# A change to a kernel

A Trainium2 kernel in raw Bass. Each change is traced through the code before it is run; then its result is given, and at the end why.

## The inputs

The reference program's inputs, by name, type and shape:

~~~text
x: float32 [32, 128, 128]
ctx_1024: float32 [32, 128, 128]
mask_BxS2_if1: int32 [32, 128]
mask_BxS2_ik1: int32 [32, 128]
L0_xattn_W0: float32 [128, 128]
L0_xattn_W1: float32 [128, 128]
L0_ffn_router_w: float32 [8, 128]
L0_ffn_w1: float32 [8, 512, 128]
L0_ffn_b1: float32 [8, 512]
L0_ffn_w2: float32 [8, 128, 512]
L0_ffn_b2: float32 [8, 128]
L1_xattn_Wq: float32 [128, 128]
L1_xattn_bq: float32 [128]
L1_xattn_Wk: float32 [128, 128]
L1_xattn_bk: float32 [128]
L1_xattn_Wv: float32 [128, 128]
L1_xattn_bv: float32 [128]
L1_xattn_Wp: float32 [128, 128]
L1_xattn_bp: float32 [128]
L1_ffn_router_w: float32 [8, 128]
L1_ffn_router_b: float32 [8]
L1_ffn_W: float32 [8, 128, 256]
L1_ffn_V: float32 [8, 128, 256]
L1_ffn_W_out: float32 [8, 256, 128]
L2_xattn_ln1_w: float32 [128]
L2_xattn_ln1_b: float32 [128]
L2_xattn_ln2_w: float32 [128]
L2_xattn_ln2_b: float32 [128]
L2_xattn_Wq: float32 [128, 1024]
L2_xattn_Wkv: float32 [128, 2048]
L2_xattn_Wo: float32 [1024, 128]
L2_ffn_gate_w: float32 [128, 8]
L2_ffn_gate_up_w: float32 [8, 128, 512]
L2_ffn_down_w: float32 [8, 256, 128]
L3_xattn_Wq_w: float32 [128, 128]
L3_xattn_Wq_b: float32 [128]
L3_xattn_Wk_w: float32 [128, 128]
L3_xattn_Wk_b: float32 [128]
L3_ffn_gate_w: float32 [128, 8]
L3_ffn_w1: float32 [8, 128, 512]
L3_ffn_b1: float32 [8, 512]
L3_ffn_w2: float32 [8, 512, 128]
L3_ffn_b2: float32 [8, 128]
~~~

## The kernel

This version passes the check below. Parts that the changes do not touch are left out, as marked.

~~~python
from contextlib import ExitStack
import concourse.bass as bass
from concourse import mybir
import numpy as np
ALU = mybir.AluOpType
ACT = mybir.ActivationFunctionType
AX = mybir.AxisListType
F32 = mybir.dt.float32
BF16 = mybir.dt.bfloat16
I32 = mybir.dt.int32
U32 = mybir.dt.uint32
F32R = mybir.dt.float32r
P = 128
B = 32
G = 4
NG = B // G
E = 8
H1 = 512
# ... lines 19 to 21 left out
FAR = 1.0e6
CAPACITY = 256
RSQRT_SEED = 1597463007.0
# ... lines 25 to 32 stand in the diff
    BIAS_AT[_n] = (_at, _w)
    _at += _w
BIAS_WIDTH = _at
ROUTER_B_AT = BIAS_WIDTH
BIAS_TOTAL = BIAS_WIDTH + P
# ... lines 38 to 40 left out
        self.counter, self.seen = counter, 0
# ... lines 42 to 49 left out
        self.counter.value = self.base + turns * len(self.names)
class Chain:
    def __init__(self, eng):
        self.eng = eng
    def link(self, ins=None):
        self.eng.drain()
class Counter:
    def __init__(self, sem):
        self.sem, self.value = sem, 0
# ... lines 59 to 69 left out
def build(nc, A, out):
    with ExitStack() as top:
        names = set()
        def sb_in(ctx, name, shape, dt=F32):
            while name in names:
                name += "_"
            names.add(name)
            return ctx.enter_context(nc.sbuf_tensor(name, shape, dt))
        def sb(name, shape, dt=F32):
            return sb_in(top, name, shape, dt)
        def counter(name):
            return Counter(top.enter_context(nc.semaphore(name)))
        ps = top.enter_context(nc.psum_tensor("psum_banks", [P, 8, 512], F32))
        bank = [ps[:, i, :] for i in range(8)]
        X = sb("x_rows", [P, B, P])
        XN = sb("normed_rows", [P, B, P])
# ... lines 86 to 95 stand in the diff
        iota8 = sb("iota8", [P, E])
# ... lines 97 to 103 stand in the diff
        LG = sb("logits", [P, B, E])
        POS = sb("slots", [P, 2, B], U32)
        SOURCE = sb("source_rows", [P, TILES_TOP2], U32)
        WT = sb("mix_weights", [P, 2, B])
        tile_expert = sb("tile_expert", [1, TILES_TOP2], I32)
        iota_tile = sb("iota_tile", [P, TILES_TOP2])
        iota_slot = sb("iota_slot", [P, P])
# ... lines 111 to 113 left out
        ys = nc.dram_tensor("expert_rows", [TILES_TOP2 * P, P], F32).ap()
        bias_dram = nc.dram_tensor("bias_split", [3, BIAS_TOTAL], BF16).ap()
# ... lines 116 to 130 left out
        pe_done = counter("pe_done")
        act_done = counter("act_done")
# ... lines 133 to 135 left out
        rows_loaded = counter("rows_loaded")
# ... lines 137 to 141 left out
        rows_here = counter("rows_here")
        sorted_in = [counter(f"sorted_in{i}") for i in range(4)]
# ... lines 144 to 155 stand in the diff
        weights_a = counter("weights_a")
        weights_b = counter("weights_b")
# ... lines 158 to 162 left out
        def group(t, g):
            return t[:, bass.ds(g * G, G), :]
# ... lines 165 to 170 stand in the diff
        def group_rows(name, i, w):
            at = (i * W + w) * G
            return A[name][at:at + G].rearrange("t p d -> p t d")
        with ExitStack() as ph:
# ... lines 175 to 182 left out
            def _(pool):
                for c in stream_counters:
                    pool.drain().then_inc(c[3].sem, 1)
                pool.memset(ident[:, :], 0.0).then_inc(pool_done.sem, 1)
# ... lines 187 to 205 left out
            def _(dve):
                for c in stream_counters:
                    dve.drain().then_inc(c[2].sem, 1)
# ... lines 209 to 211 left out
            def _(pe):
                for c in stream_counters:
                    pe.drain().then_inc(c[0].sem, 1)
            @block.scalar
            def _(act):
                for c in stream_counters:
                    act.drain().then_inc(c[1].sem, 1)
                for w in range(W):
                    act.dma_start(group(CT, w), group_rows("ctx_1024", 0, w)).then_inc(ctx_loaded[w].sem, 16)
                act.dma_start(wsmall[:, 0, :], A["L0_xattn_W0"]).then_inc(first_weights.sem, 16)
                act.dma_start(wsmall[:, 1, :], A["L0_xattn_W1"]).then_inc(first_weights.sem, 16)
        dve_done.value, pool_done.value = 1, 4
# ... lines 224 to 226 left out
        def load_the_rest(sp, bsp, mbf, mraw):
            def load(dst, src, by_element=False, c=loaded):
                sp.dma_start(dst, src, allow_slow_non_contiguous=by_element).then_inc(c.sem, 16)
                c.value += 16
# ... lines 231 to 235 left out
            for name, width in BIAS_PARTS:
                at = BIAS_AT[name][0] // P
                src = A[name] if len(A[name].shape) == 1 else A[name].rearrange("e f -> (e f)")
                load(braw[:, at:at + width // P], src.rearrange("(p c) -> p c", p=P), c=split_raw)
# ... lines 240 to 246 stand in the diff
                load(wraw[:, i, :], A[name])
            load(router[:, 1, :], A["L1_ffn_router_w"].rearrange("e h -> h e"), True)
            load(router[:, 2, :], A["L2_ffn_gate_w"])
            load(router[:, 3, :], A["L3_ffn_gate_w"])
            for i, name in enumerate(("L3_xattn_Wq_b", "L3_xattn_Wk_b", "L2_xattn_ln1_w", "L2_xattn_ln1_b",
                                      "L2_xattn_ln2_w", "L2_xattn_ln2_b")):
                load(cols[:, i:i + 1], A[name].rearrange("(p a) -> p a", a=1))
            sp.wait_ge(bias_split_made.sem, 3)
            for k in range(3):
                for name, width in BIAS_PARTS + [("router_b", P)]:
                    at = BIAS_AT.get(name, (ROUTER_B_AT,))[0]
                    sp.dma_start(bias_dram[k, at:at + width].rearrange("(p c) -> p c", p=P),
                                 bsp[:, k, at // P:(at + width) // P]).then_inc(bias_stored.sem, 16)
            sp.wait_ge(masks_split_made.sem, 1)
# ... lines 261 to 272 stand in the diff
            bits = work[:, 2, :].bitcast(I32)
            ch.link(dve.tensor_scalar(sq, var, EPS, None, ALU.add))
            dve.tensor_scalar(half, sq, -0.5, None, ALU.mult)
            ch.link(dve.tensor_scalar(bits, sq.bitcast(I32), 1, None, ALU.logical_shift_right))
            ch.link(dve.tensor_scalar(rstd.bitcast(I32), bits, -1.0, RSQRT_SEED, ALU.mult, ALU.add))
            for _ in range(3):
                ch.link(dve.tensor_tensor(sq, rstd, rstd, ALU.mult))
                ch.link(dve.tensor_tensor(sq, sq, half, ALU.mult))
                ch.link(dve.scalar_tensor_tensor(rstd, sq, 1.5, rstd, ALU.add, ALU.mult))
        def norm_all(dve, ch, st, src, dst, signal, free=None, here=None):
# ... lines 283 to 309 left out
        def combine(dve, ch, g, slots):
            for k in range(slots):
                for j in range(G):
                    t = g * G + j
                    xt = flat(X[:, bass.ds(t, 1), :])
# ... lines 315 to 360 left out
        def tail_act(act, g, i, S, tl, turn_bank):
            act.wait_ge(S.pe.sem, S.PE.at(i, "turn_tail"))
            act.copy(flat(tl["turned"][:, :, :]), turn_bank[:, :]).then_inc(S.act.sem, S.ACT.tick("tail_turned"))
# ... lines 364 to 380 left out
        def attention_0():
            with ExitStack() as ph:
# ... lines 383 to 476 left out
                def _(act):
                    def body(w, i, S, t):
                        g, A_, B_ = i * W + w, t["A"], t["B"]
                        act.wait_ge(S.pe.sem, S.PE.at(i, "turn_ctx"))
                        act.copy(flat(group(CTT, g)), A_[:, :]).then_inc(S.act.sem, S.ACT.tick("ctx_turned"))
# ... lines 482 to 484 left out
                        act.copy(t["keys"][:, 1, :], A_[:, :]).then_inc(S.act.sem, S.ACT.tick("keys_kept"))
                        yield
                        for h in range(2):
                            act.wait_ge(S.pe.sem, S.PE.at(i, f"turn_u{h}"))
                            act.copy(flat(t["uT"][:, :, :]), B_[:, :]).then_inc(S.act.sem, S.ACT.tick(f"u_turned{h}"))
# ... lines 490 to 496 left out
                            act.copy(flat(t["probsT"]), B_[:, :]).then_inc(S.act.sem, S.ACT.tick(f"p_turned{h}"))
# ... lines 498 to 502 left out
                def _(dve):
                    ch = Chain(dve)
                    def body(w, i, S, t):
                        g, A_ = i * W + w, t["A"]
                        for h in range(2):
# ... lines 508 to 516 left out
                            for j in range(G):
                                dst, add = (t["u"][:, j, :], t["u"][:, j, :]) if h == 0 else (x_tile(g)(j), t["xu"][:, j, :])
# ... lines 519 to 529 left out
                        tail_norms(dve, ch, i, SS, st, T)
                        weave(tail_dve(dve, ch, i * W + w, i, SS[w], T[w]["tl"], T[w]["A"]) for w in range(W))
# ... lines 532 to 537 stand in the diff
                oh = sb_in(ph, "one_hot", [P, 2, B, E])
                ohb = sb_in(ph, "one_hot_bf", [P, B, E], BF16)
# ... lines 540 to 572 left out
                def _(pool):
                    def eight(i, s, first):
                        pool.wait_ge(tiles_marked.sem, i + (marked0 + 1))
                        pool.tensor_tensor(hot_tile[:, s, :, :], hot_tile[:, s, :, :].bitcast(F32),
                                           pair_row[:, :, :].rearrange("p b k -> p (b k)")[:, bass.ds(i * EIGHT, EIGHT)].unsqueeze(2).to_broadcast([P, EIGHT, n_tiles]),
                                           ALU.mult).then_inc(pairs_made.sem, 1)
                    eights(pool, eight)
                dv, pv, av = dve_done.value, pe_done.value, act_done.value
                @block.vector
                def _(dve):
# ... lines 583 to 595 left out
                    if top == 2:
                        dve.tensor_tensor(ohb[:, :, :], oh[:, 0, :, :], oh[:, 1, :, :], ALU.add).then_inc(dve_done.sem, 1)
                        dve.tensor_tensor(expo[:, :, 0], MX[:, :, 1], MX[:, :, 0], ALU.subtract).then_inc(dve_done.sem, 1)
                    else:
                        dve.tensor_copy(ohb[:, :, :], oh[:, 0, :, :]).then_inc(dve_done.sem, 1)
                        dve.tensor_tensor(expo[:, :, :], LG[:, :, :], MX[:, :, 0:1].to_broadcast([P, B, E]), ALU.subtract).then_inc(dve_done.sem, 1)
                    dve.wait_ge(pe_done.sem, pv + 1)
# ... lines 603 to 637 left out
                    ch.link(dve.scalar_tensor_tensor(slot_row[:, :], slot_tile[:, :], -float(P), slots, ALU.mult, ALU.add))
                    eights(dve, eight)
                    if not capacity:
                        ch.link(dve.tensor_tensor(tcmp[:, 0:n_tiles, :], iota_tile[0:1, 0:n_tiles].unsqueeze(2).to_broadcast([1, n_tiles, E]),
# ... lines 642 to 648 stand in the diff
                    if top == 2:
                        ch.link(dve.tensor_scalar(tmp[:, :, 0], expo[:, :, 1], 1.0, None, ALU.add))
                        ch.link(dve.reciprocal(WT[:, 0, :], tmp[:, :, 0]))
                        ch.link(dve.tensor_tensor(WT[:, 1, :], WT[:, 0, :], expo[:, :, 1], ALU.mult))
                        if capacity:
                            dve.tensor_tensor(WT[:, :, :], WT[:, :, :], keep[:, :, :], ALU.mult)
                    else:
                        ch.link(dve.tensor_reduce(tmp[:, :, 0], expo[:, :, :], AX.X, ALU.add))
                        dve.reciprocal(WT[:, 0, :], tmp[:, :, 0])
                @block.scalar
                def _(act):
                    act.wait_ge(dve_done.sem, dv + 2)
                    if top == 2:
                        act.activation(expo[:, :, 1], expo[:, :, 0], ACT.Exp).then_inc(act_done.sem, 1)
# ... lines 663 to 673 stand in the diff
                    pe.matmul(bank[0][:, 0:B * E], tri[:, :], ohb[:, :, :].rearrange("p b e -> p (b e)"), start=True, stop=True)
# ... lines 675 to 689 stand in the diff
                            ins = pe.matmul(bank[7][:, 0:n_tiles], hot_row[:, s, r, :], hot_tile[:, s, r, :], start=first and s == 0 and r == 0, stop=True, skip_group_check=True)
                        ins.then_inc(pairs_summed.sem, 1)
# ... lines 692 to 699 stand in the diff
        def experts(layer):
# ... lines 701 to 721 stand in the diff
                        for u in range(UNROLL):
                            step(q * UNROLL + (2 + u), (2 + u) % UNROLL)
                    for k in range(n_tiles - 2, n_tiles + 1):
                        step(k, k % UNROLL)
                def exists(j):
# ... lines 727 to 739 stand in the diff
                        if j >= 4:
                            pool.wait_ge(rows_turned.sem, j + (rows_turned.value - 3))
# ... lines 742 to 752 stand in the diff
                                pe.wait_ge(sorted_in[u].sem, sorted_in[u].value + 16 * (j // 4 + 1))
# ... lines 754 to 862 stand in the diff
        def gather_group(pool, g, top):
            for t in range(g * G, (g + 1) * G):
                for k in range(top):
                    dst = (XN, Y1)[k]
                    pool.indirect_dma_start(dst[:, t, :], None, ys, bass.IndirectOffsetOnAxis(ap=POS[:, k, t:t + 1], axis=0)).then_inc(gathered[g % 2].sem, 16)
# ... lines 868 to 872 left out
                c.value += 16 * G * top * NG // 2
            rows_here.value += NG
# ... lines 875 to 881 stand in the diff
                        (W2[:, 0:E * 256].rearrange("p (c d) -> p c d", d=P), A["L1_ffn_W_out"].rearrange("e (c p) d -> p (e c) d", p=P))]
            elif layer == 2:
# ... lines 884 to 890 stand in the diff
            done.value += 16 * len(srcs)
        def combine_and_store(top):
            with nc.Block() as block:
# ... lines 894 to 904 left out
                def _(sp):
                    with sp.Fori(0, NG) as g:
                        sp.wait_ge(combined.sem, g + 1)
                        sp.dma_start(out[bass.ds(g * G, G), :, :].rearrange("t p d -> p t d"), group(X, g)).then_inc(stored.sem, 16)
# ... lines 909 to 918 left out
        def attention_1(top_before):
            with ExitStack() as ph:
# ... lines 921 to 946 left out
                def _(dve):
# ... lines 948 to 952 left out
                    def soft_heads(i, S, t, src, name, at):
                        dst, red = t[name], t["red"]
                        dve.wait_ge(S.pe.sem, S.PE.at(i, name))
                        ch.link(dve.tensor_reduce(red[:, at, :], heads(src), AX.X, ALU.max))
                        dve.tensor_tensor(heads(dst), heads(src), wide(red[:, at, :]), ALU.subtract).then_inc(S.dve.sem, S.DVE.tick(f"{name}_less"))
# ... lines 958 to 961 left out
                        dve.tensor_tensor(heads(dst), heads(dst), wide(red[:, at + 1, :]), ALU.mult).then_inc(S.dve.sem, S.DVE.tick(f"{name}_soft"))
                        yield
                    def body(w, i, S, t):
# ... lines 965 to 968 left out
                        dve.tensor_tensor(t["kvm"][:, :, P:VX], B_[:, 0:G].unsqueeze(2).to_broadcast([P, G, 16]),
                                          blocks[:, P:VX].unsqueeze(1).to_broadcast([P, G, 16]), ALU.mult).then_inc(S.dve.sem, S.DVE.tick("kv_masked"))
# ... lines 971 to 975 left out
                        dve.tensor_tensor(o, o, t["q"], ALU.add).then_inc(S.dve.sem, S.DVE.tick("o"))
# ... lines 977 to 992 left out
                def _(act):
                    def body(w, i, S, t):
                        g, A_, B_ = i * W + w, t["A"], t["B"]
                        def keep(step, name, dst):
                            act.wait_ge(S.pe.sem, S.PE.at(i, step))
                            act.copy(flat(t[dst][:, :, :]), B_[:, :]).then_inc(S.act.sem, S.ACT.tick(name))
# ... lines 999 to 1017 left out
                def _(pe):
# ... lines 1019 to 1025 left out
                    def body(w, i, S, t):
# ... lines 1027 to 1029 left out
                        biased(A_, 1, t["ctx"], wsmall[:, 3, :]).then_inc(S.pe.sem, S.PE.tick("k"))
                        biased(B_, 2, t["ctx"], wsmall[:, 4, :]).then_inc(S.pe.sem, S.PE.tick("v"))
# ... lines 1032 to 1037 left out
                        biased(A_, 0, t["uT"], wsmall[:, 2, :]).then_inc(S.pe.sem, S.PE.tick("q"))
# ... lines 1039 to 1057 left out
                        yield
                        pe.wait_ge(S.act.sem, S.ACT.at(i, "o_turned"))
# ... lines 1060 to 1072 stand in the diff
                T = [{"u": sb_in(ph, "u_rows2", [P, G, P]), "c": sb_in(ph, "ctx_normed", [P, G, P]),
                      "A": bank[2 * w], "B": bank[2 * w + 1]} for w in range(W)]
# ... lines 1075 to 1098 left out
                def _(pe):
                    def body(w, i, S, t):
                        for src, b_, step, normed in (("c", t["A"], "turn_c", "c"), ("u", t["B"], "turn_l", "l")):
                            pe.wait_ge(S.dve.sem, S.DVE.at(i, normed))
                            pe.wait_ge(S.act.sem, turn_before(S.ACT, i))
                            turn_group(pe, b_, tile_in(t[src])).then_inc(S.pe.sem, S.PE.tick(step))
# ... lines 1105 to 1108 left out
                def _(act):
                    def body(w, i, S, t):
                        for b_, dst, step, kept, at in ((t["A"], 0, "turn_c", "c_kept", 2), (t["B"], P, "turn_l", "l_kept", 4)):
                            act.wait_ge(S.pe.sem, S.PE.at(i, step))
                            act.activation(KVT[:, bass.ds((i * W + w) * G, G), dst:dst + P], b_[:, :].rearrange("p (j d) -> p j d", d=P), ACT.Identity, scale=cols[:, at:at + 1],
                                           bias=cols[:, at + 1:at + 2]).then_inc(S.act.sem, S.ACT.tick(kept))
# ... lines 1115 to 1119 left out
        def attention_2():
            with ExitStack() as ph:
                wqk = carve(SETA2, 2048, [P, HEADS, P])
                wvo = carve(flat(Y1[:, :, :]), 2048, [P, HEADS, P])
                raw = {"q_k_v": flat(Y1[:, 0:24, :]), "o": flat(XN[:, 24:32, :])}
# ... lines 1125 to 1135 left out
                with nc.Block() as block:
                    p0, a0 = pe_done.value, act_done.value
                    @block.sync
                    def _(sp):
                        sp.dma_start(raw["q_k_v"][:, 0:INNER], A["L2_xattn_Wq"]).then_inc(weights_x.sem, 16)
                        sp.dma_start(raw["q_k_v"][:, INNER:3 * INNER], A["L2_xattn_Wkv"]).then_inc(weights_x.sem, 16)
                        sp.dma_start(raw["o"].rearrange("p (c d) -> p c d", d=P), A["L2_xattn_Wo"].rearrange("(c p) d -> p c d", p=P)).then_inc(weights_x.sem, 16)
                    @block.tensor
                    def _(pe):
                        pe.wait_ge(weights_x.sem, 48)
                        for k in range(6):
                            for c in range(4):
                                ins = pe.transpose(bank[k][:, c * P:(c + 1) * P], raw["q_k_v"][:, (4 * k + c) * P:(4 * k + c + 1) * P], ident[:, :])
                            ins.then_inc(pe_done.sem, 1)
                        pe.wait_ge(act_done.sem, a0 + 6)
                        for k in range(8):
# ... lines 1152 to 1158 left out
                            ins.then_inc(pe_done.sem, 1)
                    @block.scalar
                    def _(act):
                        for k in range(6):
                            act.wait_ge(pe_done.sem, p0 + k + 1)
                            act.copy(turned[:, k * 512:(k + 1) * 512], bank[k][:, :]).then_inc(act_done.sem, 1)
                        for k in range(8):
                            act.wait_ge(pe_done.sem, p0 + 6 + k + 1)
                            dst = (wqk if k < 4 else wvo)[:, :, :].rearrange("p (q i r) d -> p q i r d", q=2, r=2)[:, k % 4 // 2, :, k % 2, :]
# ... lines 1168 to 1179 left out
                PARTS = ((0, 0), (0, 1), (1, 0))
# ... lines 1181 to 1202 left out
                def _(pool):
                    def copy(b, s):
                        y = flat(KVT[:, bass.ds(b, 1), :])
                        pool.tensor_copy(yparts[:, 2 * s, :], y)
                        pool.tensor_copy(flat(ycopy[:, :, :]), y)
                        pool.drain()
                        pool.tensor_tensor(yparts[:, 2 * s + 1, :], y, yparts[:, 2 * s, :].bitcast(F32), ALU.subtract).then_inc(pool_done.sem, 1)
# ... lines 1210 to 1216 left out
                def pe_step(pe, b, s, u, m):
                    par = u % 2
                    b2, u2 = batch_unit(b, u, 2)
# ... lines 1220 to 1275 left out
                def act_step(act, b, s, u, m):
# ... lines 1277 to 1290 left out
                    if there(m + 2):
                        act.wait_ge(dve_done.sem, at(D, m, "max"))
                        for h in range(4):
                            ins = act.activation(probs[:, par, h, :], bank[S_BANKS[par] + h // 2][:, (h % 2) * 256:(h % 2 + 1) * 256], ACT.Exp,
                                                 bias=nmax[:, par, h:h + 1], accum_out=sums[:, par, h:h + 1])
                    signal(act, ACs, act_done, "exp", ins)
                    keep(m - 1, "mixed", Z_BANK, flat(mixed[:, (u + 1) % 2, :, :]), "mixed_kept")
                def add_rows(dve, b, m):
                    dve.wait_ge(pe_done.sem, at(PEs, m - 1, "out"))
                    xt = flat(X[:, bass.ds(b - 1, 1), :])
# ... lines 1301 to 1366 left out
        def attention_3(top_before):
            SCALE = float(P) ** -0.5
            with ExitStack() as ph:
# ... lines 1370 to 1445 left out
                def _(dve):
                    ch = Chain(dve)
                    def body(w, i, S, t):
# ... lines 1449 to 1457 left out
                        for j in range(G):
                            xt = x_tile(g)(j)
# ... lines 1460 to 1502 left out
~~~

## The check

Each version is built for the chip and then run in the instruction-level simulator with its race detector on. The run must end, and the outputs must be finite and agree with the reference within bounds. A version can fail by a data race, a semaphore race, a deadlock, NaN or inf, wrong values, a read of memory that it has not written, or a refusal by the build. The simulator fills memory that was never written with NaN and refuses most reads of bytes that still belong to an earlier tile. The race detector takes semaphore waits and drains, with what follows from them, as order. Queue order serves between TensorE's matmuls and transposes, except in the row-tile case below; on another engine it does not order a compute instruction's write after an earlier compute instruction's read, whatever the distance. It also counts as data races, when nothing orders them, two engines on one PSUM bank and 32-partition quadrant, reads included; two matmuls from different row tiles of one tiling mode into one bank and quadrant; and two Pool instructions in which different Q7 cores both read or both write the same 16 partitions, the cores being counted from each operand's start partition. A wait on an engine's compute instruction covers its earlier compute instructions. Most reads of SBUF or PSUM bytes last written under another tensor's name are refused, padding included.

## Change 1, to the kernel above

~~~diff
--- before.py
+++ after.py
@@ -25,8 +25,8 @@
 TILES_TOP2 = (2 * B * P + E * (P - 1)) // P + 1
 TILES_TOP1 = (B * P + E * (P - 1)) // P + 1
 TILES_CAP = E * CAPACITY // P
-BIAS_PARTS = [("L0_ffn_b1", E * H1), ("L3_ffn_b1", E * H1), ("L0_ffn_b2", E * P), ("L3_ffn_b2", E * P),
-              ("L1_xattn_bq", P), ("L1_xattn_bk", P), ("L1_xattn_bv", P), ("L1_xattn_bp", P)]
+HB = H1 + H1 // P
+BIAS_PARTS = [("L1_xattn_bq", P), ("L1_xattn_bk", P), ("L1_xattn_bv", P), ("L1_xattn_bp", P)]
 BIAS_AT = {}
 _at = 0
 for _n, _w in BIAS_PARTS:
@@ -86,10 +86,10 @@
         Y1 = sb("gathered_rows", [P, B, P])
         CT = sb("ctx_rows", [P, B, P])
         CTT = sb("ctx_turned", [P, B, P])
-        SETA1 = sb("expert_w1_a", [P, E * H1])
+        SETA1 = sb("expert_w1_a", [P, E * HB])
         SETA2 = sb("expert_w2_a", [P, E * H1])
-        SETB = sb("expert_w_b", [P, 2 * E * H1])
-        SETB1, SETB2 = SETB[:, 0:E * H1], SETB[:, E * H1:2 * E * H1]
+        SETB = sb("expert_w_b", [P, E * HB + E * H1])
+        SETB1, SETB2 = SETB[:, 0:E * HB], SETB[:, E * HB:E * HB + E * H1]
         ident = sb("ident", [P, P])
         tri = sb("tri", [P, P], BF16)
         ones = sb("ones", [P, P], BF16)
@@ -97,7 +97,8 @@
         blocks = sb("head_blocks", [P, P + 16])
         wsmall = sb("wsmall", [P, 8, P])
         router = sb("router", [P, 4, E])
-        rows3 = sb("bias_rows", [3, 2 * E * P + 4 * P + P], BF16)
+        rows3 = sb("bias_rows", [3, 4 * P + P], BF16)
+        late_b1 = sb("expert_b1_late", [P, E * H1 // P])
         cols = sb("bias_cols", [P, 6])
         MX = sb("top_logits", [P, B, E])
         IX = sb("top_experts", [P, B, E])
@@ -144,12 +145,12 @@
         expert_out = [counter(f"expert_out{i}") for i in range(4)]
         rows_turned = counter("rows_turned")
         hidden_made = counter("hidden_made")
-        hidden_turned = counter("hidden_turned")
         expert_made = counter("expert_made")
         rows_turned_kept = counter("rows_turned_kept")
         gates_kept = counter("gates_kept")
+        weights_placed = counter("weights_placed")
+        b2_loaded = counter("b2_loaded")
         hidden_kept = counter("hidden_kept")
-        hidden_turned_kept = counter("hidden_turned_kept")
         expert_kept = counter("expert_kept")
         combined = counter("combined")
         stored = counter("stored")
@@ -165,6 +166,7 @@
         def flat(ap):
             return ap.rearrange("p a d -> p (a d)")
         wraw = Y1[:, 0:6, :]
+        b1raw = flat(Y1[0:2 * E * H1 // P, 6:7, :])
         NBC = BIAS_TOTAL // P
         braw = sb("bias_raw", [P, NBC])
         mask_i = flat(XN[0:1, :, :]).bitcast(I32)
@@ -240,7 +242,10 @@
             load(braw[0:E, NBC - 1:NBC], A["L1_ffn_router_b"].rearrange("(e a) -> e a", a=1), c=split_raw)
             for m, name in enumerate(("mask_BxS2_if1", "mask_BxS2_ik1")):
                 load(mraw[:, m, :], A[name].rearrange("b (q c) -> (b q) c", c=B), c=split_raw)
-            sp.dma_start(SETB1[:, :].rearrange("p (c h) -> p c h", h=P), A["L0_ffn_w1"].rearrange("e (c p) h -> p (e c) h", p=P)).then_inc(weights_b.sem, 16)
+            for i, name in enumerate(("L0_ffn_b1", "L3_ffn_b1")):
+                n = E * H1 // P
+                load(b1raw[i * n:(i + 1) * n, :], A[name].rearrange("e (c f) -> (e c) f", f=P))
+            sp.dma_start(SETB1[:, 0:E * H1].rearrange("p (c h) -> p c h", h=P), A["L0_ffn_w1"].rearrange("e (c p) h -> p (e c) h", p=P)).then_inc(weights_b.sem, 16)
             sp.dma_start(SETB2[:, :].rearrange("p (e f) -> p e f", e=E), A["L0_ffn_w2"].rearrange("e h f -> h e f")).then_inc(weights_b.sem, 16)
             for i, name in enumerate(("L1_xattn_Wq", "L1_xattn_Wk", "L1_xattn_Wv", "L1_xattn_Wp",
                                       "L3_xattn_Wq_w", "L3_xattn_Wk_w")):
@@ -261,12 +266,10 @@
             sp.dma_start(mask_dram[1, :].rearrange("(p c) -> p c", p=P), mbf[:, 1, :]).then_inc(bias_stored.sem, 16)
             bias_stored.value = 16 * (3 * (len(BIAS_PARTS) + 1) + 1)
             sp.wait_ge(bias_stored.sem, bias_stored.value)
-            at = BIAS_AT["L0_ffn_b2"][0]
-            sp.dma_start(rows3[:, :], bias_dram[:, at:at + 2 * E * P + 5 * P]).then_inc(rows_loaded.sem, 16)
+            sp.dma_start(rows3[:, :], bias_dram[:, :]).then_inc(rows_loaded.sem, 16)
             sp.wait_ge(loaded.sem, loaded.value)
         rows_loaded.value, weights_b.value = 16, 32
-        R_B2 = {"L0": 0, "L3": E * P}
-        R_SMALL = 2 * E * P
+        R_SMALL = 0
         R_ROUTER = R_SMALL + 4 * P
         def norm_scales(ch, dve, var, rstd, work):
             half, sq = work[:, 0, :], work[:, 1, :]
@@ -532,6 +535,7 @@
                 close_streams(SS, ctx=True)
         attention_0()
         EIGHT = 8
+        TURNED = 19
         def route(layer, top, capacity):
             n_tiles = {0: TILES_TOP2, 1: TILES_CAP, 2: TILES_TOP2, 3: TILES_TOP1}[layer]
             with ExitStack() as ph:
@@ -642,7 +646,7 @@
                                                   small[0:1, 1, :].unsqueeze(1).to_broadcast([1, n_tiles, E]), ALU.is_ge))
                         ch.link(dve.tensor_reduce(tsum[:, 0:n_tiles], tcmp[:, 0:n_tiles, :], AX.X, ALU.add))
                         dve.tensor_scalar(tile_expert[:, 0:n_tiles], tsum[:, 0:n_tiles], float(E - 1), None, ALU.min)
-                    dve.wait_ge(pe_done.sem, pv + 2 + (18 if layer == 0 else 0))
+                    dve.wait_ge(pe_done.sem, pv + 2 + (TURNED if layer == 0 else 0))
                     dve.tensor_copy(SOURCE[:, 0:n_tiles], bank[7][:, 0:n_tiles])
                     dve.wait_ge(act_done.sem, av + 1)
                     ch.link()
@@ -663,11 +667,17 @@
                     else:
                         act.activation(expo[:, :, :], expo[:, :, :], ACT.Exp).then_inc(act_done.sem, 1)
                     if layer == 0:
-                        for i in range(18):
+                        for i in range(TURNED):
                             act.wait_ge(pe_done.sem, pv + 2 + i)
-                            n = 256 if i == 17 else 512
-                            dst = (SETA1, SETA2, flat(wsmall[:, 2:8, :]))[i // 8]
-                            act.copy(dst[:, (i % 8) * 512:(i % 8) * 512 + n], bank[2 + i % 6][:, 0:n]).then_inc(act_done.sem, 1)
+                            if i == 18:
+                                n = E * H1 // P
+                                act.copy(SETA1[:, :].rearrange("p (e f) -> p e f", f=HB)[:, :, H1:HB],
+                                         bank[2 + i % 6][:, 0:n].rearrange("p (e c) -> p e c", e=E))
+                                act.copy(late_b1[:, :], bank[2 + i % 6][:, n:2 * n]).then_inc(act_done.sem, 1)
+                            else:
+                                n, step = 256 if i == 17 else 512, HB if i < 8 else 512
+                                dst = (SETA1, SETA2, flat(wsmall[:, 2:8, :]))[i // 8]
+                                act.copy(dst[:, (i % 8) * step:(i % 8) * step + n], bank[2 + i % 6][:, 0:n]).then_inc(act_done.sem, 1)
                 @block.tensor
                 def _(pe):
                     pe.wait_ge(dve_done.sem, dv + 1)
@@ -675,15 +685,19 @@
                     pe.matmul(bank[1][:, 0:B * E], ones[:, :], ohb[:, :, :].rearrange("p b e -> p (b e)"), start=True, stop=True).then_inc(pe_done.sem, 1)
                     if layer == 0:
                         pe.wait_ge(weights_b.sem, weights_b.value)
-                        for i in range(18):
+                        for i in range(TURNED):
                             if i >= 6:
                                 pe.wait_ge(act_done.sem, av + 2 + i - 6)
-                            raw = (SETB1, SETB2, flat(wraw[:, :, :]))[i // 8]
-                            for j in range(2 if i == 17 else 4):
-                                c = (i % 8) * 4 + j
-                                ins = pe.transpose(bank[2 + i % 6][:, j * P:(j + 1) * P], raw[:, c * P:(c + 1) * P], ident[:, :])
+                            if i == 18:
+                                n = 2 * E * H1 // P
+                                ins = pe.transpose(bank[2 + i % 6][:, 0:n], b1raw[:, :], ident[0:n, 0:n])
+                            else:
+                                raw = (SETB1, SETB2, flat(wraw[:, :, :]))[i // 8]
+                                for j in range(2 if i == 17 else 4):
+                                    c = (i % 8) * 4 + j
+                                    ins = pe.transpose(bank[2 + i % 6][:, j * P:(j + 1) * P], raw[:, c * P:(c + 1) * P], ident[:, :])
                             ins.then_inc(pe_done.sem, 1)
-                        pe.wait_ge(act_done.sem, av + 2 + 17)
+                        pe.wait_ge(act_done.sem, av + 2 + TURNED - 1)
                     def eight(i, s, first):
                         pe.wait_ge(pairs_made.sem, i + (pairs0 + 1))
                         for r in range(EIGHT):
@@ -692,8 +706,8 @@
                     eights(pe, eight)
                     pe.drain().then_inc(pe_done.sem, 1)
             dve_done.value += 2
-            pe_done.value += 2 + (18 if layer == 0 else 0)
-            act_done.value += 1 + (18 if layer == 0 else 0)
+            pe_done.value += 2 + (TURNED if layer == 0 else 0)
+            act_done.value += 1 + (TURNED if layer == 0 else 0)
             rows_stored.value += 16
             for c in (tiles_marked, pairs_made, pairs_summed):
                 c.value += PAIRS // EIGHT
@@ -701,21 +715,29 @@
             n_tiles = {0: TILES_TOP2, 1: TILES_CAP, 2: TILES_TOP2, 3: TILES_TOP1}[layer]
             W1, W2 = (SETA1, SETA2) if layer in (0, 2) else (SETB1, SETB2)
             gated = layer in (1, 2)
+            fixed = layer == 1
             NC = 2 if gated else 4
+            WIDE = H1 if gated else HB
+            PARTS = 2
             UNROLL = 4
             with ExitStack() as ph:
                 xr = sb_in(ph, "tile_rows", [P, 4, P])
                 xt = sb_in(ph, "tile_turned", [P, 2, P])
-                hid = sb_in(ph, "hidden", [P, 2, NC * P])
-                gat = sb_in(ph, "gate", [P, 2, 256])
-                hidT = sb_in(ph, "hidden_turned_sb", [P, 2, NC * P])
+                w1 = sb_in(ph, "tile_w1", [P, UNROLL, WIDE])
+                gat = sb_in(ph, "gate", [P, 2, 2 * P])
+                hidT = sb_in(ph, "hidden", [P, 2, NC * P])
                 yo = sb_in(ph, "expert_rows_sb", [P, 4, P])
-                b1 = sb_in(ph, "expert_b1", [3, E * H1], BF16)
-                b1_here = rows_loaded.value + 16
+                b2 = sb_in(ph, "expert_b2", [P, E * P])
                 block = ph.enter_context(nc.Block())
+                b2_here = b2_loaded.value + 16
+                weights_here = {0: None, 1: weights_b, 2: weights_a, 3: weights_b}[layer]
                 def tile_of(rows, j):
                     return rows.rearrange("(t p) d -> t p d", p=P)[bass.ds(j, 1), :, :].rearrange("a p d -> (a p) d")
                 def run(eng, step):
+                    if fixed:
+                        for k in range(-2, n_tiles + 1):
+                            step(k, k % UNROLL)
+                        return
                     for k in range(-2, 2):
                         step(k, k % UNROLL)
                     with eng.Fori(0, (n_tiles - 4) // UNROLL) as q:
@@ -727,13 +749,30 @@
                     return not isinstance(j, int) or 0 <= j < n_tiles
                 def beyond(j, n):
                     return not isinstance(j, int) or j >= n
+                def hidden_bank(s, half):
+                    return bank[2 + 2 * (s % 2) + half]
+                def expert_of(eng, j):
+                    if fixed:
+                        return j // 2
+                    return eng.value_load(tile_expert[0:1, bass.ds(j, 1)], min_val=0, max_val=E - 1)
                 @block.sync
                 def _(sp):
                     if not gated:
-                        at, width = BIAS_AT[f"L{layer}_ffn_b1"]
-                        sp.dma_start(b1[:, :], bias_dram[:, at:at + width]).then_inc(rows_loaded.sem, 16)
+                        sp.dma_start(b2[:, :], A[f"L{layer}_ffn_b2"].rearrange("(o e) f -> o (e f)", o=1).to_broadcast([P, E * P])).then_inc(b2_loaded.sem, 16)
                     if layer in (0, 2):
                         load_expert_weights(sp, layer + 1)
+                    def store(j, s):
+                        sp.wait_ge(expert_kept.sem, j + (expert_kept.value + 1))
+                        sp.dma_start(tile_of(ys, j), yo[:, s, :]).then_inc(expert_out[s].sem, 16)
+                    if fixed:
+                        for j in range(n_tiles):
+                            store(j, j % UNROLL)
+                    else:
+                        with sp.Fori(0, n_tiles // UNROLL) as q:
+                            for u in range(UNROLL):
+                                store(q * UNROLL + u, u)
+                    for s in range(4):
+                        sp.wait_ge(expert_out[s].sem, expert_out[s].value + 16 * (n_tiles // 4))
                 @block.gpsimd
                 def _(pool):
                     for j in range(n_tiles):
@@ -742,11 +781,8 @@
                         pool.indirect_dma_start(xr[:, j % 4, :], None, xn, bass.IndirectOffsetOnAxis(ap=SOURCE[:, j:j + 1], axis=0)).then_inc(sorted_in[j % 4].sem, 16)
                 @block.tensor
                 def _(pe):
-                    if not gated:
-                        pe.wait_ge(rows_loaded.sem, b1_here)
-                    if layer:
-                        done = weights_a if layer == 2 else weights_b
-                        pe.wait_ge(done.sem, done.value)
+                    if weights_here:
+                        pe.wait_ge(weights_here.sem, weights_here.value)
                     def turn_rows(j, u):
                         if exists(j):
                             if isinstance(j, int):
@@ -754,109 +790,98 @@
                             else:
                                 pe.wait_ge(sorted_in[u].sem, (j - u) * 4 + (sorted_in[u].value + 16))
                             pe.transpose(bank[u % 2][:, 0:P], xr[:, u, :], ident[:, :]).then_inc(rows_turned.sem, 1)
-                    def expert_of(j):
-                        if layer == 1 or not exists(j):
-                            return None
-                        return pe.value_load(tile_expert[0:1, bass.ds(j, 1)], min_val=0, max_val=E - 1)
-                    def hidden(j, u, e):
+                    def hidden(j, u):
                         if exists(j):
-                            if layer == 1:
-                                off = (j // 2) * H1 if isinstance(j, int) else (j - u % 2) * (H1 // 2)
-                            else:
-                                off = e * H1
                             pe.wait_ge(rows_turned_kept.sem, j + (rows_turned_kept.value + 1))
-                            out_ = bank[2 + u % 2]
-                            ins = pe.matmul(out_[:, :], xt[:, u % 2, :], W1[:, bass.ds(off, H1)], start=True, stop=gated)
-                            if not gated:
-                                ins = pe.matmul(out_[:, :], ones[0:3, :], b1[:, bass.ds(off, H1)], start=False, stop=True)
-                            ins.then_inc(hidden_made.sem, 1)
-                    def turn_hidden(j, u):
+                            if not fixed:
+                                pe.wait_ge(weights_placed.sem, j + (weights_placed.value + 1))
+                            for n in range(4):
+                                c = (n + 2) % 4 if fixed else n
+                                w = W1[:, (j // 2) * H1 + c * P:(j // 2) * H1 + (c + 1) * P] if fixed else w1[:, u, c * P:(c + 1) * P]
+                                ins = pe.matmul(hidden_bank(u, n // 2)[:, n % 2 * P:(n % 2 + 1) * P], w, xt[:, u % 2, :], start=True, stop=True)
+                                if n % 2:
+                                    ins.then_inc(hidden_made.sem, 1)
+                    def rows_out(j, u):
                         if exists(j):
+                            off = expert_of(pe, j) * (NC * P)
                             pe.wait_ge(hidden_kept.sem, j + (hidden_kept.value + 1))
-                            for c in range(NC):
-                                ins = pe.transpose(bank[4 + u % 2][:, c * P:(c + 1) * P], hid[:, u % 2, c * P:(c + 1) * P], ident[:, :])
-                            ins.then_inc(hidden_turned.sem, 1)
-                    def rows_out(j, u, e):
-                        if exists(j):
-                            if layer == 1:
-                                off = (j // 2) * NC * P if isinstance(j, int) else (j - u % 2) * (NC * P // 2)
-                            else:
-                                off = e * (NC * P)
-                            pe.wait_ge(hidden_turned_kept.sem, j + (hidden_turned_kept.value + 1))
                             if beyond(j, 2):
                                 pe.wait_ge(expert_kept.sem, j + (expert_kept.value - 1))
                             out_ = bank[6 + u % 2]
                             for c in range(NC):
                                 ins = pe.matmul(out_[:, 0:P], hidT[:, u % 2, c * P:(c + 1) * P], W2[:, bass.ds(off + c * P, P)],
-                                                start=(c == 0), stop=(gated and c == NC - 1))
-                            if not gated:
-                                ins = pe.matmul(out_[:, 0:P], ones[0:3, :], rows3[:, bass.ds(e * P + R_B2[f"L{layer}"], P)], start=False, stop=True)
+                                                start=(c == 0), stop=(c == NC - 1))
                             ins.then_inc(expert_made.sem, 1)
                     def step(k, u):
-                        if u == 2:
-                            known.clear()
                         turn_rows(k + 2, (u + 2) % 4)
-                        hidden(k + 1, (u + 1) % 4, known[(u + 1) % 4] if (u + 1) % 4 in known else expert_of(k + 1))
-                        if u in (2, 3):
-                            known[(u + 3) % 4] = expert_of(k - 1)
-                        if u != 1:
-                            known[(u + 2) % 4] = expert_of(k + 2)
-                        turn_hidden(k, u)
-                        rows_out(k - 1, (u + 3) % 4, known[(u + 3) % 4] if (u + 3) % 4 in known else expert_of(k - 1))
-                    known = {}
+                        hidden(k + 1, (u + 1) % 4)
+                        rows_out(k, u)
                     run(pe, step)
+                def slot_is_free(eng, j, s):
+                    if isinstance(j, int):
+                        if j >= 4:
+                            eng.wait_ge(expert_out[s].sem, expert_out[s].value + 16 * (j // 4))
+                    else:
+                        eng.wait_ge(expert_out[s].sem, (j - s) * 4 + expert_out[s].value)
                 @block.scalar
                 def _(act):
-                    def store(j, s):
+                    def step(k, u):
+                        j, s = k + 1, (u + 1) % 4
                         if exists(j):
-                            act.wait_ge(expert_kept.sem, j + (expert_kept.value + 1))
-                            act.dma_start(tile_of(ys, j), yo[:, s, :]).then_inc(expert_out[s].sem, 16)
-                    def step(k, u):
-                        store(k - 2, (u + 2) % 4)
-                        j, s = k + 1, (u + 1) % 2
-                        if exists(j):
-                            act.wait_ge(hidden_made.sem, j + (hidden_made.value + 1))
                             if gated:
-                                half = 256 if layer == 1 else 0
-                                act.activation(gat[:, s, :], bank[2 + s][:, half:half + 256], ACT.Silu).then_inc(gates_kept.sem, 1)
+                                act.wait_ge(hidden_made.sem, j * PARTS + (hidden_made.value + 1))
+                                act.activation(gat[:, s % 2, :], hidden_bank(s, 0)[:, 0:2 * P], ACT.Silu).then_inc(gates_kept.sem, 1)
                             else:
-                                act.activation(hid[:, s, :], bank[2 + s][:, :], ACT.Gelu).then_inc(hidden_kept.sem, 1)
+                                for c in range(NC):
+                                    if c % 2 == 0:
+                                        act.wait_ge(hidden_made.sem, j * PARTS + (hidden_made.value + 1 + c // 2))
+                                    ins = act.activation(hidT[:, s % 2, c * P:(c + 1) * P], hidden_bank(s, c // 2)[:, c % 2 * P:(c % 2 + 1) * P], ACT.Gelu, bias=w1[:, s, H1 + c:H1 + c + 1])
+                                ins.then_inc(hidden_kept.sem, 1)
+                        j, s = k - 1, (u + 3) % 4
+                        if gated and exists(j):
+                            act.wait_ge(expert_made.sem, j + (expert_made.value + 1))
+                            slot_is_free(act, j, s)
+                            act.copy(yo[:, s, :], bank[6 + s % 2][:, 0:P]).then_inc(expert_kept.sem, 1)
                     run(act, step)
-                    store(n_tiles - 1, 3)
-                    for s in range(4):
-                        act.wait_ge(expert_out[s].sem, expert_out[s].value + 16 * (n_tiles // 4))
                 @block.vector
                 def _(dve):
+                    if weights_here:
+                        dve.wait_ge(weights_here.sem, weights_here.value)
+                    if layer == 3:
+                        dve.tensor_copy(W1[:, :].rearrange("p (e f) -> p e f", f=HB)[:, :, H1:HB], late_b1[:, :].rearrange("p (e c) -> p e c", e=E))
+                        dve.drain()
+                    if not gated:
+                        dve.wait_ge(b2_loaded.sem, b2_here)
                     def step(k, u):
-                        j, s = k + 2, u % 2
+                        j, s = k - 1, (u + 3) % 4
+                        if not gated and exists(j):
+                            off = expert_of(dve, j) * P
+                            dve.wait_ge(expert_made.sem, j + (expert_made.value + 1))
+                            slot_is_free(dve, j, s)
+                            dve.tensor_tensor(yo[:, s, :], bank[6 + s % 2][:, 0:P], b2[:, bass.ds(off, P)], ALU.add).then_inc(expert_kept.sem, 1)
+                        j, s = k + 2, (u + 2) % 4
                         if exists(j):
+                            if not fixed:
+                                off = expert_of(dve, j) * WIDE
                             dve.wait_ge(rows_turned.sem, j + (rows_turned.value + 1))
-                            dve.tensor_copy(xt[:, s, :], bank[s][:, 0:P]).then_inc(rows_turned_kept.sem, 1)
+                            dve.tensor_copy(xt[:, s % 2, :], bank[s % 2][:, 0:P]).then_inc(rows_turned_kept.sem, 1)
+                            if not fixed:
+                                dve.tensor_copy(w1[:, s, :], W1[:, bass.ds(off, WIDE)]).then_inc(weights_placed.sem, 1)
                         j, s = k + 1, (u + 1) % 2
                         if gated and exists(j):
                             dve.wait_ge(gates_kept.sem, j + (gates_kept.value + 1))
-                            half = 0 if layer == 1 else 256
-                            dve.tensor_tensor(hid[:, s, :], bank[2 + s][:, half:half + 256], gat[:, s, :], ALU.mult).then_inc(hidden_kept.sem, 1)
-                        j, s = k, u % 2
-                        if exists(j):
-                            dve.wait_ge(hidden_turned.sem, j + (hidden_turned.value + 1))
-                            dve.tensor_copy(hidT[:, s, :], bank[4 + s][:, 0:NC * P]).then_inc(hidden_turned_kept.sem, 1)
-                        j, s = k - 1, (u + 3) % 4
-                        if exists(j):
-                            dve.wait_ge(expert_made.sem, j + (expert_made.value + 1))
-                            if isinstance(j, int):
-                                if j >= 4:
-                                    dve.wait_ge(expert_out[s].sem, expert_out[s].value + 16 * (j // 4))
-                            else:
-                                dve.wait_ge(expert_out[s].sem, (j - s) * 4 + expert_out[s].value)
-                            dve.tensor_copy(yo[:, s, :], bank[6 + s % 2][:, 0:P]).then_inc(expert_kept.sem, 1)
+                            dve.wait_ge(hidden_made.sem, j * PARTS + (hidden_made.value + 2))
+                            dve.tensor_tensor(hidT[:, s, :], hidden_bank(s, 1)[:, 0:2 * P], gat[:, s, :], ALU.mult).then_inc(hidden_kept.sem, 1)
                     run(dve, step)
-            for c in (rows_turned, hidden_made, hidden_turned, expert_made, rows_turned_kept, hidden_kept, hidden_turned_kept, expert_kept):
+            for c in (rows_turned, expert_made, rows_turned_kept, hidden_kept, expert_kept):
                 c.value += n_tiles
+            hidden_made.value += PARTS * n_tiles
             if gated:
                 gates_kept.value += n_tiles
             else:
-                rows_loaded.value += 16
+                b2_loaded.value += 16
+            if not fixed:
+                weights_placed.value += n_tiles
             for s in range(4):
                 sorted_in[s].value += 16 * (n_tiles // 4)
                 expert_out[s].value += 16 * (n_tiles // 4)
@@ -875,7 +900,7 @@
         def load_expert_weights(sp, layer):
             W1, W2 = (SETA1, SETA2) if layer in (0, 2) else (SETB1, SETB2)
             done = weights_a if layer in (0, 2) else weights_b
-            w1v = W1[:, :].rearrange("p (e f) -> p e f", e=E)
+            w1v = W1[:, 0:E * H1].rearrange("p (e f) -> p e f", e=E)
             if layer == 1:
                 srcs = [(w1v[:, :, 0:256], A["L1_ffn_W"].rearrange("e d f -> d e f")),
                         (w1v[:, :, 256:512], A["L1_ffn_V"].rearrange("e d f -> d e f")),
@@ -884,7 +909,7 @@
                 srcs = [(w1v, A["L2_ffn_gate_up_w"].rearrange("e d f -> d e f")),
                         (W2[:, 0:E * 256].rearrange("p (c d) -> p c d", d=P), A["L2_ffn_down_w"].rearrange("e (c p) d -> p (e c) d", p=P))]
             else:
-                srcs = [(w1v, A["L3_ffn_w1"].rearrange("e d f -> d e f")),
+                srcs = [(W1[:, :].rearrange("p (e f) -> p e f", f=HB)[:, :, 0:H1], A["L3_ffn_w1"].rearrange("e d f -> d e f")),
                         (W2[:, :].rearrange("p (c d) -> p c d", d=P), A["L3_ffn_w2"].rearrange("e (c p) d -> p (e c) d", p=P))]
             for dst, src in srcs:
                 sp.dma_start(dst, src).then_inc(done.sem, 16)
@@ -1060,13 +1085,14 @@
                         biased(A_, 3, t["uT"], wsmall[:, 5, :]).then_inc(S.pe.sem, S.PE.tick("proj"))
                         yield
                         yield from tail_pe(pe, i, S, t["tl"], 1, B_, A_)
+                    pe.wait_ge(rows_loaded.sem, rows_loaded.value)
                     with pe.Fori(0, TURNS) as i:
                         weave(body(w, i, SS[w], T[w]) for w in range(W))
                 close_streams(SS, ctx=True)
                 close_gathers(top_before)
         HEADS, HD = 16, 64
         INNER = HEADS * HD
-        KVT = SETB[:, :].rearrange("p (b k) -> p b k", k=2 * P)
+        KVT = SETB[:, 0:B * 2 * P].rearrange("p (b k) -> p b k", k=2 * P)
         def attention_2_norms(top_before):
             with ExitStack() as ph:
                 SS = streams(pe=["turn_c", "turn_l"], act=["c_kept", "l_kept"], dve=["c", "l"], tail=False)
~~~

### Trace

1. Inventory.
 - BIAS_PARTS keeps four P-wide parts, and HB = 516.
 - SETA1, SETB, SETB1, SETB2 and KVT are resized.
 - rows3 becomes [3, 640]; late_b1 [128, 32] is new.
 - Counters: hidden_turned and its _kept go; weights_placed and b2_loaded come.
 - b1raw is Y1[0:64, 6], loaded under `loaded`. rows3 is loaded whole, with R_SMALL = 0.
 - route(0) makes 19 transposes.
 - experts: hidden is computed already transposed in banks 2 to 5; w1, b2 and hidT are the buffers; stores move to SP.
 - load_expert_weights uses new strides; attention_1 waits on rows_loaded.

2. Bias layout. The four parts sit at 0, 128, 256, 384, so BIAS_WIDTH = 512, ROUTER_B_AT = 512, BIAS_TOTAL = 640 and NBC = 5. `rows3[:, :], bias_dram[:, :]` is [3,640] on both sides; R_ROUTER = 512 matches. bias_stored is 16*(3*5+1) = 256 for 15 stores plus one mask store. These agree.

3. Did the removed `pe.wait_ge(rows_loaded.sem, b1_here)` protect rows3? Yes, in layer 0. The replacement is `pe.wait_ge(rows_loaded.sem, rows_loaded.value)` = 16 ahead of attention_1's loop, where `biased` first needs those rows. Only one increment of 16 remains on that semaphore. Closed.

4. Route transposes. PE increments pe_done once for the ones matmul, 19 times for transposes and once at the drain: 21 = 2 + TURNED, which DVE awaits. ACT gives the Exp plus 19 = 20; PE's last wait is av+2+18 = av+20. For i = 18 the bank is 2, last used at i = 12; PE waits av+14, exactly the increment of copy 12. The ACT copy into SETA1 lacks an increment, but the late_b1 copy after it carries one, and a wait on it covers the earlier one.

5. Shapes at i = 18. b1raw is [64,128], identity 64x64, output [128,64]. Columns 0:32 are L0's (e c), viewed [128,8,4] against SETA1's [128,8,4] at H1:HB. Columns 32:64 go to late_b1. Partition f and chunk c give the bias of feature c*128+f, as later used. For i < 8 the destination is i*516, one expert each, since SETB1 holds four chunks per expert.

6. Can b1raw be read before it lands? Its loads count in `loaded`, which SP awaits at the end of load_the_rest, as for wraw. Whether any unprinted buffer is carved from Y1[:, 6] meanwhile lies in left-out lines; no printed line puts one there.

7. SETB: 4128 + 4096 = 8224 columns; KVT takes 8192. Layer 3 overwrites the columns: DMA fills 0:512 per expert, and DVE, after weights_b, copies late_b1 into 512:516 and drains before the w1 copies read them. Layers 1 and 2 use stride 512 on both the load and the read. The largest ungated slice ends at 7*516+516 = 4128. In bounds.

8. Loop counts. n_tiles is 72, 16, 72, 40. For 72: prologue k = -2..1, loop 17*4 gives k = 2..69, epilogue 70..72. Symbolic k+2 peaks at 71, k-1 starts at 1. SP stores 18*4 = 72 tiles, giving 16*18 per expert_out semaphore.

9. Is hidden's bank reuse unguarded? hidden(j) writes banks 2+2*(j%2) and the next without waiting for readers of j-2 there. PE issued rows_out(j-2) one step earlier, and that waited hidden_kept >= j-1, meaning tile j-2 was consumed. For j = 2: step 0's rows_out(0) waits 1, then step 1 runs hidden(2). In gated layers hidden_kept comes from DVE after gates_kept, so ACT's read is covered too.

10. hidT, two slots: ACT writes tile j after hidden_made >= 2j+1; that matmul follows rows_out(j-2) on PE, the previous reader. Gated DVE waits 2j+2, the same. gat tile j follows hidden_made j, hence hidden_kept j-2, hence DVE's read.

11. w1, four slots: DVE writes tile k+2 after rows_turned >= k+3. PE's turn_rows(k+2) follows hidden(k), and rows_out(k-2), which waited hidden_kept k-1, hence ACT's bias reads of tile k-2. So both old readers are done. ACT's new bias read follows hidden_made, whose matmul waited weights_placed. xt tile k+2 follows hidden(k) likewise. Bank j%2 is refilled after PE saw rows_turned_kept for j-2.

12. PSUM conflicts. hidden_made rises after each pair: ACT reads half 0 while PE writes half 1, in another bank. Gated ACT takes half 0 and DVE half 1, again separate. `start=True` for the second matmul of a bank clears written bits, not data, as the Trainium skill's PSUM page states, and nothing accumulates there. rows_out waits expert_kept >= j-1 before reusing bank 6 + j%2.

13. Gate halves. Layer 1 places c = 2,3 in half 0, so Silu takes columns 256:512, as the old `half = 256`. Layer 2 takes 0:256. Preserved.

14. yo: tile j needs expert_out[s] at base + 16*(j//4); the symbolic (j-s)*4 equals that for j = 5, s = 1: 16. Store j waits expert_kept j+1. One DMA per slot semaphore is in flight.

15. Deadlock? At middle step k = 10: DVE waits expert_made of 9, PE step 9, which needs hidden_kept 9 from ACT step 8 and expert_kept of 7 from DVE step 8. PE's hidden(11) needs DVE step 9's copies. Gated ACT step 10's copy of tile 9 needs DVE step 8's product. Every edge points to an earlier step, or to an earlier action of the same one.

16. b2: the DRAM source repeats over 128 partitions, fills all 1024 columns, and DVE waits b2_here. The add has one PSUM input. value_load now runs on DVE; tile_expert comes from the previous block, as PE's loads already did. How many registers the builder allows is not printed.

17. Space per partition, ungated: hid -4096, b1 -8192, w1 +8256, b2 +4096, net +64 bytes. Outside, rows3 loses 4096, SETA1, SETB and late_b1 gain 384. Smaller overall.

18. Weighing: no fault follows from printed lines. The riskiest access is ACT's bias read and slot reuse of w1, closed by `dve.wait_ge(rows_turned.sem, ...)` with PE's earlier hidden_kept wait. Residual doubt is the unprinted use of Y1 and the registers. The forecast is a pass.

Verdict before the run: it passes the check (chance of passing: 77 in 100).

### Result

The version passed the check. It also gave the right result on a Trainium2 chip.

## Why change 1 passed

A near version failed with a semaphore race:

~~~text
SemaphoreRace: The program ends on core 0 but no engine of the core is ordered after these semaphore increments. Wait for each on core 0 before the program ends (a plain Pool drain also waits for Pool's own DMAs):
  semaphore $141 rows_loaded: SP (I-189) (incremented it to 16)
~~~

From that version to this one:

~~~diff
--- before.py
+++ after.py
@@ -1086,4 +1086,5 @@
                         yield
                         yield from tail_pe(pe, i, S, t["tl"], 1, B_, A_)
+                    pe.wait_ge(rows_loaded.sem, rows_loaded.value)
                     with pe.Fori(0, TURNS) as i:
                         weave(body(w, i, SS[w], T[w]) for w in range(W))
~~~

The easiest place to break was the ordering of the SP load `sp.dma_start(rows3[:, :], bias_dram[:, :]).then_inc(rows_loaded.sem, 16)`. After it, `load_the_rest` waits on `loaded`, not on `rows_loaded`. In the kernel before the change, PE met this increment through `pe.wait_ge(rows_loaded.sem, b1_here)`, which was 32 in layer 0 and so needed the first 16. The expert bias rows no longer use that semaphore, so the wait goes.

The one line `pe.wait_ge(rows_loaded.sem, rows_loaded.value)` before attention_1's loop takes its place, with value 16. The near version differs in that line alone. Its message names `rows_loaded`, incremented to 16 by SP, with no engine ordered after it when the program ends. The rule, a DMA's increment like this one ordered before the end, comes from the message.

The line likely also orders attention_1's `biased` matmuls after the landing of `rows3`. Their bias operand is in left-out lines, and the message names no data race. The Trainium skill's DMA page states that landed data is assured only by the full completion count of 16, so issue on SP would not do. What the near version would do on a chip is not run.

The trace in hindsight. Step 3 decided it: it found the removed `b1_here` wait, its replacement and the value 16. It argued from the reading of `rows3` and missed the program-end rule that the near version met. Step 1 is false in "route(0) makes 19 transposes": 17 rounds of four, one of two and one of one make 71 transposes in 19 rounds, each round with one increment. Step 1 is also false in calling `SETB2` and `KVT` resized: `SETB2` keeps its 4096 columns and only starts at 4128 instead of 4096, and `KVT` keeps its 8192 columns, now as a slice of the longer `SETB`. Step 6 rested on left-out uses of `Y1`, and step 16 left the builder's register count open; the pass settles both for this build, and the chip run gave right values. Step 3's use of `rows3` by `biased` also rests on left-out lines.

To carry over. When a change removes a wait together with its buffer, list every other DMA that increments the same semaphore, and check that the engine that reads the data is still ordered after each before it reads, and that some engine is ordered after each before the program ends.
